# A change to a kernel

A Trainium2 kernel in raw Bass. Each change is traced through the code before it is run; then its result is given, and at the end why.

## The inputs

From the reference program:

~~~python
kernel_name = 'mk_adj_resnorm_d1_adj_r2_fb550d'
_drawn_inputs = setup_inputs
def setup_inputs(seed: int=0):
    np.random.seed(seed)
    _w = jnp.asarray
    def _rec_inputs():
        import jax
        import jax.numpy as jnp
        _gk = jax.random.key(seed)
        x = 7.22e-05 + 1 * jax.random.normal(jax.random.fold_in(_gk, 1), (2048, 512), jnp.float32)
        _w = (1.0 + jnp.arange(2048, dtype=jnp.float32)) ** (-0.5)
        _w = _w / _w.mean()
        _pij = jnp.clip(0.000976562 * _w[:, None] * _w[None, :], 0.0, 1.0)
        _a = jax.random.uniform(jax.random.fold_in(_gk, 2), (2048, 2048)) < _pij
        _a = jnp.logical_or(_a, jnp.swapaxes(_a, -1, -2))
        _a = jnp.logical_or(_a, jnp.eye(2048, dtype=bool))
        _af = _a.astype(jnp.float32)
        _d = jnp.maximum(_af.sum(-1), 1.0) ** (-0.5)
        _af = _af * _d[..., :, None] * _d[..., None, :]
        adj = _af
        return (x, adj)
    x, adj = _rec_inputs()
    def _L0_gnn_setup():
        import jax, jax.numpy as jnp
        import numpy as np
        N = 4096
        D = 512
        def adjacent_mat(adj):
            adj = adj + jnp.eye(adj.shape[0], dtype=adj.dtype)
            deg = jnp.sum(adj, axis=1)
            dinv = jnp.where(deg > 0, deg ** (-0.5), 0.0).astype(adj.dtype)
            return dinv[:, None] * adj * dinv[None, :]
        key = jax.random.key(seed)
        k1, k2 = jax.random.split(key)
        x = jax.random.normal(k1, (N, D), dtype=jnp.float32)
        Coefficient2 = 1e-08 * jnp.ones((N, N), dtype=jnp.float32)
        A = jax.random.uniform(k2, (N, N), dtype=jnp.float32)
        return {'x': x, 'Coefficient2': Coefficient2, 'A': A}
    _L0_gnn_all = _L0_gnn_setup()
    _L0_gnn_in = {k: v for k, v in _L0_gnn_all.items() if k in ()}
    del _L0_gnn_all
    return {'x': x, 'adj': adj}
def setup_inputs(seed=0):
    import zlib
    import numpy as np
    out = dict(_drawn_inputs(seed))
    spreads = {}
    factors = {}
    for name, (base, spread) in spreads.items():
        noise = np.random.default_rng([zlib.crc32(name.encode()), seed]).standard_normal(out[name].shape)
        drawn = base * np.exp(spread * noise) if base else spread * noise
        out[name] = jnp.asarray(drawn.astype(out[name].dtype))
    for name, factor in factors.items():
        out[name] = (out[name] * factor).astype(out[name].dtype)
    return out
~~~

## The kernel

This version passes the check below.

~~~python
def build(nc, x, adj, out):
    from contextlib import ExitStack
    import concourse.bass as bass
    from concourse import mybir
    F32, F32R, BF16 = mybir.dt.float32, mybir.dt.float32r, mybir.dt.bfloat16
    ALU = mybir.AluOpType
    ACT = mybir.ActivationFunctionType
    AX = mybir.AxisListType
    P = 128
    N, D = x.shape
    NB = N // P
    G = 4
    NR = NB - G
    CB = 4
    NC = NB // CB
    DEPTH = 4
    LOTS = 6
    FIRST_M, CS_AFTER, CS_MID = 1, 1, 3
    LEFT = [3, 3, 3, 3, 4, 4] + [5] * (NB - 6)
    FIRST_SUM, FIRST_HIGH, FIRST_LOW = {0: (0, 1), 1: (3,)}, {0: (0, 1), 1: (2, 3)}, {1: (1,), 2: (2, 3)}
    U_ORDER = [0, 1, 2, 3, 4, 5, 6, 7, 8, 9, 11, 12, 14, 15, 10, 13]
    U_HIGH = {(14, 0): 2, (14, 1): 2, (15, 0): 2}
    U_EARLY = 2
    U_VECTOR = (7, 9, 11)
    PANEL1_AFTER = 13
    LATE = 4
    EPS = 1e-5
    TINY = 1e-30
    F = 4
    S = 32
    NS = P // S
    NT = NB // NS
    SPAN = N // NS
    a_rows_strips = adj.rearrange("(m u q) (s c) -> m s q u c", u=NS, q=S, c=SPAN)
    a_cols_strips = adj.rearrange("(s t b) (m c) -> m s b t c", s=NS, b=S, c=P)
    a_rows = adj.rearrange("(b p) n -> b p n", p=P)
    a_cols = adj.rearrange("(k p) (m c) -> m p k c", p=P, c=P)
    x_rows = x.rearrange("(b p) d -> b p d", p=P)
    out_rows = out.rearrange("(b p) d -> b p d", p=P)
    ctx = ExitStack()
    with ctx:
        place = [16640]
        def at(name, shape, dt, offset):
            return nc.alloc_sbuf_tensor_at(name, shape, dt, offset=offset)
        def sb(name, shape, dt):
            size = F
            for n in shape[1:]:
                size *= n
            offset = place[0]
            place[0] += -(-size // 32) * 32
            return at(name, shape, dt, offset), offset
        def sem(name):
            return ctx.enter_context(nc.semaphore(name))
        u_hi, u_hi_at = sb("u_hi", [P, NB, D], F32R)
        u_lo, u_lo_at = sb("u_lo", [P, NB, D], F32R)
        u_raw = at("u_raw", [P, NB, D], F32, u_lo_at)
        UT = NB // 2
        un = at("un", [P, 2, D], F32, u_hi_at + UT * D * F)
        un_lo = at("un_lo", [P, 3, D], F32R, u_hi_at + (UT + 2) * D * F)
        un_hi = at("un_hi", [P, 3, D], F32R, u_hi_at + (UT + 5) * D * F)
        z, z_at = sb("z", [P, 2, NB, D], F32R)
        z_hi, z_lo = z[:, 0], z[:, 1]
        z_hi_at, z_lo_at = z_at, z_at + NB * D * F
        w0_hi = at("w0_hi", [P, LOTS, G, P], F32R, z_hi_at)
        w0_lo = at("w0_lo", [P, LOTS, G, P], F32R, z_lo_at)
        x_slots = [at(f"x_slots{h}", [P, 2, D], F32, where + LOTS * G * P * F) for h, where in
                   enumerate((z_hi_at, z_lo_at))]
        x_in = [x_slots[h][:, n] for h in range(2) for n in range(2)]
        rows_x = at("rows_x", [P, DEPTH - 2, NB, P], F32, z_hi_at + NB // 2 * D * F)
        cols_x = at("cols_x", [P, DEPTH - 2, NB, P], F32, z_lo_at + NB // 2 * D * F)
        w_hi, w_hi_at = sb("w_hi", [P, 2, NB, P], F32R)
        w_lo, w_lo_at = sb("w_lo", [P, 2, NB, P], F32R)
        at_first = at("at_first", [P, NB, P], F32, w_lo_at + NB * P * F)
        junk = at("junk", [P, 2, NB, P], BF16, w_hi_at + NB * P * F)
        rows, _ = sb("rows", [P, 2, NB, P], F32)
        cols, _ = sb("cols", [P, 2, NB, P], F32)
        row_strips = [rows[:, h].rearrange("p b c -> p (b c)").rearrange("p (u c) -> p u c", c=SPAN) for h in range(2)]
        col_acc, col_acc_at = sb("col_acc", [P, NB, P], F32)
        z_raw = at("z_raw", [P, 2, 2, D], F32R, col_acc_at)
        x_res = at("x_res", [P, 2, D], F32, col_acc_at)
        y_out = at("y_out", [P, 2, D], F32, col_acc_at + 2 * D * F)
        ident, _ = sb("ident", [P, P], F32)
        ident2, _ = sb("ident2", [P, P], F32)
        ones, _ = sb("ones", [P, 1], F32)
        mhalf, _ = sb("mhalf", [P, 1], F32)
        row_sum, _ = sb("row_sum", [P, 2, NB], F32)
        deg_part, _ = sb("deg_part", [P, NB], F32)
        deg, _ = sb("deg", [P, NB], F32)
        deg_pos, _ = sb("deg_pos", [P, NB], F32)
        deg_safe, _ = sb("deg_safe", [P, NB], F32)
        deg_pow, _ = sb("deg_pow", [P, NB], F32)
        dinv, _ = sb("dinv", [P, NB], F32)
        dinv_half, _ = sb("dinv_half", [P, NB], F32)
        stats, _ = sb("stats", [P, 2, 6], F32)
        mean_var, _ = sb("mean_var", [P, 2, 2], F32)
        var_eps, _ = sb("var_eps", [P, 2], F32)
        rstd, _ = sb("rstd", [P, 2], F32)
        ps = ctx.enter_context(nc.psum_tensor("ps", [P, 8, CB * P], F32))
        acc0 = [ps[:, m] for m in range(G)]
        tp = [ps[:, n].rearrange("p (b c) -> p b c", c=P) for n in (G, G + 1)]
        csum = ps[:, G + 2]
        acc = [ps[:, G + 3], ps[:, G + 2]]
        s_const = sem("constants_made")
        s_ident = sem("ident_made")
        s_rx = [sem(f"row_and_x_loaded{s}") for s in range(4)]
        s_c = [sem(f"col_part_loaded{s}") for s in range(4)]
        s_r0 = [sem(f"row0_half_loaded{h}") for h in range(2)]
        s_c0 = [sem(f"col0_half_loaded{h}") for h in range(2)]
        s_x0 = sem("x0_loaded")
        s_t0 = sem("g0_transposed")
        s_diag0 = sem("g0_diag_added")
        s_add0 = sem("g0_chunk_added")
        s_hi0 = sem("g0_hi_ready")
        s_lo0 = sem("g0_lo_ready")
        s_hiw = sem("g0_mirror_hi_ready")
        s_rsum = sem("row_summed")
        s_cnext = sem("col_acc_next_made")
        s_cmid = sem("col_acc_near_made")
        s_cacc = sem("col_acc_made")
        s_ones = sem("col_sum_in_psum")
        s_dpart = sem("deg_part_made")
        s_deg = sem("deg_made")
        s_safe = sem("deg_safe_made")
        s_pos = sem("deg_pos_made")
        s_pow = sem("deg_pow_made")
        s_dinv = sem("dinv_made")
        s_dhalf = sem("dinv_half_made")
        s_uh = sem("u_hi_ready")
        s_ul = sem("u_lo_ready")
        s_prod = sem("g0_step_done")
        s_used = sem("g0_u_used")
        s_row = [sem(f"row_loaded{s}") for s in range(2)]
        s_col = [sem(f"col_loaded{s}") for s in range(2)]
        s_row2 = [sem(f"row_loaded_again{s}") for s in range(2)]
        s_xres = [sem(f"xres_loaded{s}") for s in range(2)]
        s_out = [sem(f"out_stored{s}") for s in range(2)]
        s_un = sem("u_made")
        s_ustrip = [sem(f"u_in_strips{s}") for s in range(2)]
        s_uhs = sem("u_strips_hi_ready")
        s_uls = sem("u_strips_lo_ready")
        s_ulv = sem("u_strips_lo_ready_v")
        s_zstrip = [sem(f"z_in_strips{s}") for s in range(2)]
        s_at = sem("at_made")
        s_tr = sem("row0_transposed")
        s_evac = sem("row0_copied")
        s_diag = sem("diag_added")
        s_w = sem("w_summed")
        s_hi = sem("hi_ready")
        s_lo = sem("lo_ready")
        s_mm = sem("panel_done")
        s_zh = sem("z_hi_ready")
        s_zl = sem("z_lo_ready")
        s_zlast = sem("z_lo_of_last_ready")
        s_res = sem("residual_added")
        s_stat = sem("stats_made")
        s_var = sem("var_made")
        s_veps = sem("var_eps_made")
        s_rstd = sem("rstd_made")
        s_y = sem("y_normalised")
        block = ctx.enter_context(nc.Block())
        def piece(t, k, b0, b1):
            slot, shift = k % DEPTH, 0
            if k >= NB - DEPTH:
                slot, shift = 2 + k % 2, k - DEPTH * ((k - NB + DEPTH) // 2)
            of = ((rows, cols), (rows_x, cols_x))[slot // 2][t]
            return of[:, slot % 2, b0 - shift:b1 - shift, :]
        def chunks_of(k):
            return [(b, min(b + CB, NB)) for b in range(k, NB, CB)]
        def mirrored(k):
            return NR <= k < NB - 1
        def chunk_at(k):
            return sum(len(chunks_of(j)) + mirrored(j) for j in range(k))
        def chunk_end(k):
            return chunk_at(k) + len(chunks_of(k))
        def row_x_count(k):
            return 32 * (k // 4 + (k % 4 > 0))
        def col_count(k):
            return 16 * (k // 4 + (k % 4 > 0))
        def pieces_of(k):
            cs = chunks_of(k)
            if len(cs) == 1:
                return [(k, NB, chunk_end(k))]
            first = (len(cs) + 1) // 2
            return [(k, cs[first - 1][1], chunk_at(k) + first), (cs[first][0], NB, chunk_end(k))]
        def pieces_end(k):
            return sum(len(pieces_of(j)) for j in range(k + 1))
        HALF = NB // 2
        @block.sync
        def _(sp):
            def load_first():
                for h in range(2):
                    sp.dma_start(rows[:, 0, HALF * h:HALF * h + HALF].rearrange("p b c -> p (b c)"),
                                 a_rows[0, :, HALF * h * P:(HALF * h + HALF) * P]).then_inc(s_r0[h], 16)
                for h in range(2):
                    b = max(1, HALF * h)
                    sp.dma_start(piece(1, 0, b, HALF * h + HALF), a_cols[0, :, b:HALF * h + HALF]).then_inc(s_c0[h], 16)
                sp.dma_start(x_in[0], x_rows[0]).then_inc(s_x0, 16)
            def load_step(k):
                if k >= DEPTH:
                    sp.wait_ge(s_t0, chunk_end(k - DEPTH))
                if DEPTH <= k < NB - DEPTH:
                    sp.wait_ge(s_rsum, pieces_end(k - DEPTH))
                    sp.wait_ge(s_cacc, k - DEPTH + 1)
                    sp.wait_ge(s_lo0, k - DEPTH + 1)
                sp.dma_start(piece(0, k, k, NB).rearrange("p b c -> p (b c)"),
                             a_rows[k, :, k * P:N]).then_inc(s_rx[k % 4], 16)
                if k == DEPTH:
                    sp.wait_ge(s_lo, NC)
                if k < NB - 1:
                    sp.dma_start(piece(1, k, k + 1, NB), a_cols[k, :, k + 1:NB]).then_inc(s_c[k % 4], 16)
                if k >= 4:
                    sp.wait_ge(s_ul, k - 3)
                    sp.wait_ge(s_un, k - 3)
                sp.dma_start(x_in[k % 4], x_rows[k]).then_inc(s_rx[k % 4], 16)
            def place_of(k):
                return S * (k // NT), NS * (k % NT)
            def u_to_strips(k):
                part, tile = place_of(k)
                sp.wait_ge(s_un, k + 1)
                for a in range(NS):
                    sp.dma_start(u_raw[part:part + S, tile + a], un[S * a:S * a + S, k % 2]).then_inc(s_ustrip[k % 2], 16)
            def z_to_strips(n, m):
                part, tile = place_of(m)
                if m < NR:
                    sp.wait_ge(s_zl, m + 1)
                else:
                    sp.wait_ge(s_zlast, m - NR + 1)
                for a in range(NS):
                    sp.dma_start(z[part:part + S, :, tile + a].bitcast(F32), z_raw[S * a:S * a + S, n % 2].bitcast(F32)).then_inc(
                        s_zstrip[n % 2], 16)
            def load_row_strips(m, slot, signal):
                for s in range(NS):
                    sp.dma_start(row_strips[slot][S * s:S * s + S], a_rows_strips[m, s]).then_inc(signal, 16)
            def load_col_strips(p):
                for s in range(NS):
                    sp.dma_start(cols[S * s:S * s + S, p % 2], a_cols_strips[p, s]).then_inc(s_col[p % 2], 16)
            def slot_free(k):
                sp.wait_ge(s_t0, chunk_end(k))
                sp.wait_ge(s_rsum, pieces_end(k))
                sp.wait_ge(s_cacc, k + 1)
                sp.wait_ge(s_lo0, k + 1)
            load_first()
            for k in range(1, NB):
                if k >= LATE:
                    u_to_strips(k - LATE)
                load_step(k)
                if k == PANEL1_AFTER:
                    slot_free(NB - 2 * DEPTH)
                    load_row_strips(1, 0, s_row[0])
                    slot_free(NB - 2 * DEPTH + 1)
                    load_col_strips(1)
                elif k == PANEL1_AFTER + 1:
                    load_col_strips(2)
            for k in range(NB - LATE, NB):
                u_to_strips(k)
            sp.wait_ge(s_at, NC)
            load_row_strips(2, 0, s_row[0])
            made = [0, NR, NR + 1, 1, 2, NR + 2, NR + 3] + list(range(3, NR))
            def next_row(p):
                sp.wait_ge(s_at, NC * p)
                load_row_strips(p + 1, 0, s_row[0])
            def next_col(p):
                sp.wait_ge(s_lo, NC * p + NC)
                load_col_strips(p + 2)
            next_col(1)
            next_row(2)
            for n in range(3):
                z_to_strips(n, made[n])
            next_col(2)
            z_to_strips(3, made[3])
            next_row(3)
            z_to_strips(4, made[4])
            next_col(3)
            z_to_strips(5, made[5])
            next_row(4)
            z_to_strips(6, made[6])
            next_col(4)
            z_to_strips(7, made[7])
            for p in range(5, NR - 1):
                next_row(p)
                if p < NR - 2:
                    next_col(p)
                z_to_strips(p + G - 1, p - 1)
            sp.wait_ge(s_at, NC * (NR - 1))
            load_row_strips(0, 0, s_row2[0])
            sp.wait_ge(s_w, NC * NR)
            load_row_strips(1, 1, s_row2[1])
            z_to_strips(NB - 2, NR - 2)
            z_to_strips(NB - 1, NR - 1)
            sp.wait_ge(s_zstrip[0], 64 * (NB // 2))
            for j in range(2):
                sp.dma_start(x_res[:, j], x_rows[j]).then_inc(s_xres[j], 16)
            def next_panel(q, j):
                sp.wait_ge(s_at, NC * (NR + q))
                load_row_strips(q + 2, j, s_row2[j])
                sp.wait_ge(s_res, q + 1)
                sp.dma_start(x_res[:, j], x_rows[q + 2]).then_inc(s_xres[j], 16)
                store(q, j)
            def store(q, j):
                sp.wait_ge(s_y, q + 1)
                sp.dma_start(out_rows[q], y_out[:, j]).then_inc(s_out[j], 16)
            with sp.Fori(0, NB // 2 - 1) as i:
                for j in range(2):
                    next_panel(2 * i + j, j)
            for j in range(2):
                store(NB - 2 + j, j)
            for j in range(2):
                sp.wait_ge(s_out[j], 16 * (NB // 2))
        @block.gpsimd
        def _(pool):
            nc.gpsimd.memset(ones[:], 1.0).then_inc(s_const, 1)
            nc.gpsimd.memset(ident[:], 0.0).then_inc(s_const, 1)
            nc.gpsimd.memset(ident2[:], 0.0).then_inc(s_const, 1)
            nc.gpsimd.memset(mhalf[:], -0.5).then_inc(s_const, 1)
            nc.gpsimd.memset(col_acc[:], 0.0).then_inc(s_const, 1)
            pool.wait_ge(s_const, 5)
            for t, v in ((ident, 1.0), (ident2, 2.0)):
                nc.gpsimd.affine_select(out=t[:], in_=t[:], compare_op=ALU.not_equal, fill=v, base=0,
                                        pattern=[[-1, P]], channel_multiplier=1).then_inc(s_ident, 1)
            def invert_root(k):
                pool.wait_ge(s_safe, k + 1)
                nc.gpsimd.tensor_tensor(deg_pow[:, k:k + 1], deg_safe[:, k:k + 1], mhalf[:],
                                        ALU.pow).then_inc(s_pow, 1)
                pool.wait_ge(s_pow, k + 1)
                pool.wait_ge(s_pos, k + 1)
                nc.gpsimd.tensor_tensor(dinv[:, k:k + 1], deg_pow[:, k:k + 1], deg_pos[:, k:k + 1],
                                        ALU.mult).then_inc(s_dinv, 1)
            def accumulate(k, b0, b1, chunks, signal):
                pool.wait_ge(s_add0, chunks)
                return nc.gpsimd.tensor_tensor(col_acc[:, b0:b1], col_acc[:, b0:b1], piece(0, k, b0, b1),
                                               ALU.add).then_inc(signal, 1)
            def u_low_strips(n):
                t = U_ORDER[n]
                pool.wait_ge(s_uhs, n + 1)
                nc.gpsimd.tensor_tensor(u_lo[:, t], u_raw[:, t], u_hi[:, t], ALU.subtract).then_inc(s_uls, 1)
            def add_identity(p):
                s, tile = p // NT, NS * (p % NT)
                pool.wait_ge(s_col[p % 2], 64 * ((p + 1) // 2))
                for a in range(NS):
                    diag = cols[:, p % 2, tile + a, S * a:S * a + S]
                    last = nc.gpsimd.tensor_tensor(diag, diag, ident2[:, S * s:S * s + S], ALU.add)
                last.then_inc(s_diag, 1)
            for k in range(NB):
                n = chunk_at(k)
                b = k + 2
                if k < NB - 1:
                    if k >= 1:
                        pool.wait_ge(s_cacc, k)
                    accumulate(k, k + 1, b, n + 1, s_cnext)
                if len(chunks_of(k)) > 2:
                    b = k + 2 * CB
                    accumulate(k, k + 2, b, n + 2, s_cmid)
                invert_root(k)
                if b < NB:
                    accumulate(k, b, NB, chunk_end(k), s_cacc)
                if k == NR + 1:
                    add_identity(1)
                if k == NB - 2:
                    for n in range(U_EARLY):
                        u_low_strips(n)
            for n in range(U_EARLY, NB):
                if n not in U_VECTOR:
                    u_low_strips(n)
                if n == UT:
                    add_identity(2)
            for p in range(3, NR):
                add_identity(p)
            def rstd_of(q, j):
                pool.wait_ge(s_veps, q + 1)
                nc.gpsimd.tensor_tensor(rstd[:, j:j + 1], var_eps[:, j:j + 1], mhalf[:], ALU.pow).then_inc(s_rstd, 1)
            with pool.Fori(0, NB // 2) as i:
                for j in range(2):
                    rstd_of(2 * i + j, j)
        @block.tensor
        def _(pe):
            def passes(out_, hi, lo, mov_hi, mov_lo, first, last):
                nc.tensor.matmul(out_, hi, mov_hi, start=first, stop=False)
                nc.tensor.matmul(out_, hi, mov_lo, start=False, stop=False)
                return nc.tensor.matmul(out_, lo, mov_hi, start=False, stop=last)
            def transposes(bank, src, s):
                for b in range(src.shape[1]):
                    last = nc.tensor.transpose(tp[bank][:, b], src[:, b], ident[:])
                last.then_inc(s, 1)
            def transpose_chunk(k, n, b0, b1):
                if n < 2:
                    pe.wait_ge(s_evac, n + NC - 1)
                else:
                    pe.wait_ge(s_add0, n - 1)
                if k == 0:
                    pe.wait_ge(s_c0[(b1 - 1) // HALF], 16)
                elif b0 == k:
                    pe.wait_ge(s_rx[k % 4], row_x_count(k))
                    if k < NB - 1:
                        pe.wait_ge(s_c[k % 4], col_count(k))
                for b in range(b0, b1):
                    src = piece(0 if b == k else 1, k, b, b + 1)[:, 0]
                    last = nc.tensor.transpose(tp[n % 2][:, b - b0], src, ident[:])
                last.then_inc(s_t0, 1)
            def mirror_step(k):
                n = chunk_end(k)
                pe.wait_ge(s_add0, n)
                transposes(n % 2, piece(0, k, k + 1, NB), s_t0)
            def col_sums(k):
                pe.wait_ge(s_cnext, k)
                pe.wait_ge(s_deg, k)
                nc.tensor.matmul(csum[:, k:k + 1], col_acc[:, k], ones[:], start=True, stop=True).then_inc(s_ones, 1)
            def multiply0(k, m):
                if m == 0:
                    pe.wait_ge(s_ul, k + 1)
                    pe.wait_ge(s_lo0, k + 1)
                    if k > NR:
                        pe.wait_ge(s_add0, chunk_end(k - 1) + 1)
                if m < G:
                    last = passes(acc0[m], w0_hi[:, k % LOTS, m], w0_lo[:, k % LOTS, m], un_hi[:, k % 3], un_lo[:, k % 3],
                                  k == 0, k == NB - 1)
                    if m == G - 1:
                        last.then_inc(s_prod, 1)
                else:
                    pe.wait_ge(s_lo, k // CB + 1)
                    last = passes(acc[0], w_hi[:, 0, k], w_lo[:, 0, k], un_hi[:, k % 3], un_lo[:, k % 3],
                                  k == 0, k == NB - 1)
                    last.then_inc(s_mm if k == NB - 1 else s_used, 1)
            pe.wait_ge(s_ident, 2)
            for c in range(NC):
                pe.wait_ge(s_r0[CB * c // HALF], 16)
                if c >= 2:
                    pe.wait_ge(s_evac, c - 1)
                transposes(c % 2, rows[:, 0, CB * c:CB * c + CB], s_tr)
            left_over = []
            for k in range(NB):
                if k >= 1 and mirrored(k - 1):
                    mirror_step(k - 1)
                for n, (b0, b1) in enumerate(chunks_of(k)):
                    if n >= FIRST_M and left_over:
                        multiply0(*left_over.pop(0))
                    transpose_chunk(k, chunk_at(k) + n, b0, b1)
                    if 1 <= k < NR and n == min(CS_AFTER, len(chunks_of(k)) - 1):
                        col_sums(k)
                if k >= 1:
                    left_over += [(k - 1, m) for m in range(G + 1)]
                while len(left_over) > LEFT[k]:
                    if k >= NR and len(left_over) == LEFT[k] + CS_MID:
                        col_sums(k)
                    multiply0(*left_over.pop(0))
            for k, m in left_over:
                multiply0(k, m)
            for m in range(G + 1):
                multiply0(NB - 1, m)
            def multiply(g, j, mov_hi, mov_lo, tile_ready=lambda n: None, order=range(NB)):
                chunks = 0
                for n, t in enumerate(order):
                    if t // CB >= chunks:
                        chunks = t // CB + 1
                        pe.wait_ge(s_lo, NC * g + chunks)
                    tile_ready(n)
                    last = passes(acc[j], w_hi[:, j, t], w_lo[:, j, t], mov_hi[:, t], mov_lo[:, t],
                                  n == 0, n == NB - 1)
                last.then_inc(s_mm, 1)
            def u_ready(n):
                by_vector = sum(m <= n for m in U_VECTOR)
                if n in U_VECTOR:
                    pe.wait_ge(s_ulv, by_vector)
                else:
                    pe.wait_ge(s_uls, n + 1 - by_vector)
            multiply(1, 1, u_hi, u_lo, u_ready, U_ORDER)
            with pe.Fori(0, NR // 2 - 1) as i:
                for j in range(2):
                    p = 2 * i + 2 + j
                    pe.wait_ge(s_zl, p - 1)
                    multiply(p, j, u_hi, u_lo)
            def z_ready(t):
                if t % NS == 0:
                    n = NB - NT + t // NS
                    for m in (n, n - 1):
                        pe.wait_ge(s_zstrip[m % 2], 64 * (m // 2 + 1))
            pe.wait_ge(s_zl, NR - 1)
            multiply(NR, 0, z_hi, z_lo, z_ready)
            pe.wait_ge(s_zl, NR)
            multiply(NR + 1, 1, z_hi, z_lo)
            with pe.Fori(1, NB // 2) as i:
                for j in range(2):
                    q = 2 * i + j
                    pe.wait_ge(s_res, q - 1)
                    multiply(NR + q, j, z_hi, z_lo)
        @block.scalar
        def _(act):
            for c in range(NC):
                act.wait_ge(s_tr, c + 1)
                nc.scalar.activation(at_first[:, CB * c:CB * c + CB], tp[c % 2], ACT.Copy).then_inc(s_evac, 1)
            def high_first(c):
                act.wait_ge(s_w, c + 1)
                nc.scalar.activation(w_hi[:, 0, CB * c:CB * c + CB], cols[:, 0, CB * c:CB * c + CB],
                                     ACT.Copy).then_inc(s_hi, 1)
            u_tiles = iter(U_ORDER)
            def u_high_strips(count):
                for _ in range(count):
                    t = next(u_tiles)
                    k = NB - NT + t // NS
                    for n in (k, k - 1):
                        act.wait_ge(s_ustrip[n % 2], 64 * (n // 2 + 1))
                    if t >= UT:
                        act.wait_ge(s_ustrip[1], 64 * (NB // 2))
                        last = {11: 14, 14: 14, 12: 15, 15: 15, 10: NB, 13: NB}.get(t)
                        if last == NB:
                            act.wait_ge(s_prod, NB)
                            act.wait_ge(s_mm, 1)
                        elif last:
                            act.wait_ge(s_used, last)
                    nc.scalar.activation(u_hi[:, t], u_raw[:, t], ACT.Copy).then_inc(s_uhs, 1)
            def high1_chunk(p, j, c):
                act.wait_ge(s_w, NC * p + c + 1)
                nc.scalar.activation(w_hi[:, j, CB * c:CB * c + CB], cols[:, j, CB * c:CB * c + CB],
                                     ACT.Copy).then_inc(s_hi, 1)
            def high1(p, j):
                for c in range(NC):
                    high1_chunk(p, j, c)
            for k in range(NB):
                if k >= 1 and mirrored(k - 1):
                    j = k - 1
                    act.wait_ge(s_t0, chunk_end(j) + 1)
                    act.wait_ge(s_prod, NB - LOTS)
                    nc.scalar.activation(w0_hi[:, k % LOTS:k % LOTS + NB - k, j - NR], tp[chunk_end(j) % 2][:, 0:NB - k],
                                         ACT.Copy).then_inc(s_hiw, 1)
                if k >= 2:
                    act.wait_ge(s_rsum, pieces_end(k - 2))
                for t, (b0, b1, chunks) in enumerate(pieces_of(k)):
                    if k < NR:
                        act.wait_ge(s_add0, chunks)
                    else:
                        act.wait_ge(s_diag0, k - NR + 1)
                    nc.scalar.activation(junk[:, k % 2, b0:b1], piece(0, k, b0, b1), ACT.Copy,
                                         accum_out=row_sum[:, t, k:k + 1]).then_inc(s_rsum, 1)
                if k >= LOTS:
                    act.wait_ge(s_prod, k - LOTS + 1)
                b = max(k, NR)
                nc.scalar.activation(w0_hi[:, k % LOTS, b - NR:G], piece(0, k, b, NB), ACT.Copy).then_inc(s_hi0, 1)
                u_high_strips(U_HIGH.get((k, 0), 0))
                if k == NB - 1:
                    high1_chunk(1, 1, 0)
                if k == 0:
                    act.wait_ge(s_x0, 16)
                act.wait_ge(s_dinv, k + 1)
                if k >= 3:
                    act.wait_ge(s_used, k - 2)
                nc.scalar.activation(un_hi[:, k % 3], x_in[k % 4], ACT.Copy, scale=dinv[:, k:k + 1]).then_inc(s_uh, 1)
                if k >= 2:
                    act.wait_ge(s_ustrip[k % 2], 64 * (k // 2))
                nc.scalar.activation(un[:, k % 2], x_in[k % 4], ACT.Copy, scale=dinv[:, k:k + 1]).then_inc(s_un, 1)
                u_high_strips(U_HIGH.get((k, 1), 0))
                for c in FIRST_HIGH.get(k, ()):
                    high_first(c)
            def z_high(n, m, src, j):
                if not isinstance(n, int) or n >= 2:
                    act.wait_ge(s_zstrip[j], 64 * z_round(n))
                nc.scalar.activation(z_raw[:, j, 0], src, ACT.Copy, scale=dinv_half[:, bass.ds(m, 1)]).then_inc(s_zh, 1)
            def z_round(n):
                return n // 2
            u_high_strips(2)
            for c in range(1, NC):
                high1_chunk(1, 1, c)
            u_high_strips(NB - 8)
            act.wait_ge(s_prod, NB)
            act.wait_ge(s_mm, 1)
            act.wait_ge(s_dhalf, 1)
            z_high(0, 0, acc[0], 0)
            z_high(1, NR, acc0[0], 1)
            high1(2, 0)
            def z_after(p, i, j):
                act.wait_ge(s_mm, p + 1)
                act.wait_ge(s_zstrip[j], 64 * (i + G // 2))
                nc.scalar.activation(z_raw[:, j, 0], acc[j], ACT.Copy,
                                     scale=dinv_half[:, bass.ds(p, 1)]).then_inc(s_zh, 1)
            z_high(2, NR + 1, acc0[1], 0)
            act.wait_ge(s_mm, 2)
            z_high(3, 1, acc[1], 1)
            high1(3, 1)
            act.wait_ge(s_mm, 3)
            z_high(4, 2, acc[0], 0)
            z_high(5, NR + 2, acc0[2], 1)
            high1(4, 0)
            z_high(6, NR + 3, acc0[3], 0)
            z_after(3, 1, 1)
            with act.Fori(2, NR // 2 - 1) as i:
                for j in range(2):
                    p = 2 * i + j
                    act.wait_ge(s_mm, p)
                    high1(p + 1, 1 - j)
                    z_after(p, i, j)
            act.wait_ge(s_mm, NR - 2)
            high1(NR - 1, 1)
            z_after(NR - 2, NR // 2 - 1, 0)
            def high2(q, j):
                act.wait_ge(s_mm, NR + q - 1)
                for c in range(NC):
                    act.wait_ge(s_at, NC * (NR - 1 + q) + c + 1)
                    nc.scalar.activation(w_hi[:, j, CB * c:CB * c + CB], cols[:, j, CB * c:CB * c + CB],
                                         ACT.Copy).then_inc(s_hi, 1)
            high2(0, 0)
            z_after(NR - 1, NR // 2 - 1, 1)
            high2(1, 1)
            with act.Fori(1, NB // 2) as i:
                for j in range(2):
                    high2(2 * i + j, j)
        @block.vector
        def _(dve):
            dve.wait_ge(s_ident, 2)
            def add(out_, a, b, s):
                return nc.vector.tensor_tensor(out_, a, b, ALU.add).then_inc(s, 1)
            def degrees(k):
                two = len(pieces_of(k)) == 2
                made, signal = (deg_part, s_dpart) if two else (deg, s_deg)
                dve.wait_ge(s_rsum, pieces_end(k) - two)
                if k == 0:
                    nc.vector.tensor_scalar(made[:, 0:1], row_sum[:, 0, 0:1], 0.5, None, ALU.mult).then_inc(signal, 1)
                else:
                    dve.wait_ge(s_ones, k)
                    nc.vector.tensor_scalar(made[:, k:k + 1], csum[:, k:k + 1], row_sum[:, 0, k:k + 1], 0.5, ALU.add,
                                            ALU.mult).then_inc(signal, 1)
                if two:
                    dve.wait_ge(s_rsum, pieces_end(k))
                    dve.wait_ge(s_dpart, k + 1)
                    nc.vector.tensor_scalar(deg[:, k:k + 1], row_sum[:, 1, k:k + 1], 0.5, deg_part[:, k:k + 1],
                                            ALU.mult, ALU.add).then_inc(s_deg, 1)
                dve.wait_ge(s_deg, k + 1)
                one = 1.0 if k < NR else 0.0
                nc.vector.tensor_scalar(deg_safe[:, k:k + 1], deg[:, k:k + 1], one, TINY, ALU.add,
                                        ALU.max).then_inc(s_safe, 1)
                nc.vector.tensor_scalar(deg_pos[:, k:k + 1], deg[:, k:k + 1], -one, None, ALU.is_gt).then_inc(s_pos, 1)
            def u_low(k):
                dve.wait_ge(s_uh, k + 1)
                nc.vector.scalar_tensor_tensor(un_lo[:, k % 3], x_in[k % 4], dinv[:, k:k + 1], un_hi[:, k % 3], ALU.mult,
                                               ALU.subtract).then_inc(s_ul, 1)
            def low(g, j, c, src):
                dve.wait_ge(s_hi, NC * g + c + 1)
                nc.vector.tensor_tensor(w_lo[:, j, CB * c:CB * c + CB], src, w_hi[:, j, CB * c:CB * c + CB],
                                        ALU.subtract).then_inc(s_lo, 1)
            def transpose_chunk(c, source, target):
                nc.vector.transpose(target[:, CB * c:CB * c + CB].rearrange("p t (u q) -> p u t q", q=S),
                                    source[:, :, P * c:P * c + P].rearrange("p u (t q) -> p u t q", q=S)
                                    ).then_inc(s_at, 1)
            def panel1(p, j):
                def sum_chunk(c):
                    dve.wait_ge(s_at, NC * (p - 1) + c + 1)
                    add(cols[:, j, CB * c:CB * c + CB], rows[:, 1, CB * c:CB * c + CB],
                        cols[:, j, CB * c:CB * c + CB], s_w)
                def low_chunk(c):
                    low(p, j, c, cols[:, j, CB * c:CB * c + CB])
                dve.wait_ge(s_row[0], 64 * p)
                dve.wait_ge(s_w, NC * p)
                transpose_chunk(0, row_strips[0], rows[:, 1])
                transpose_chunk(1, row_strips[0], rows[:, 1])
                yield
                dve.wait_ge(s_diag, p + 1)
                sum_chunk(0)
                transpose_chunk(2, row_strips[0], rows[:, 1])
                sum_chunk(1)
                yield
                transpose_chunk(3, row_strips[0], rows[:, 1])
                sum_chunk(2)
                low_chunk(0)
                sum_chunk(3)
                yield
                for c in range(1, NC):
                    low_chunk(c)
            def whole(pieces):
                for _ in pieces:
                    pass
            def sum_first(c):
                b = CB * c
                if c == 0:
                    dve.wait_ge(s_add0, 1)
                    add(cols[:, 0, 0], rows[:, 0, 0], ident2[:], s_diag)
                    b = 1
                dve.wait_ge(s_evac, c + 1)
                add(cols[:, 0, b:CB * c + CB], at_first[:, b:CB * c + CB], cols[:, 0, b:CB * c + CB], s_w)
            first_pieces = panel1(1, 1)
            for k in range(NB):
                if k >= 1 and mirrored(k - 1):
                    dve.wait_ge(s_hiw, k - NR)
                    nc.vector.tensor_tensor(w0_lo[:, k % LOTS:k % LOTS + NB - k, k - 1 - NR], tp[chunk_end(k - 1) % 2][:, 0:NB - k],
                                            w0_hi[:, k % LOTS:k % LOTS + NB - k, k - 1 - NR], ALU.subtract).then_inc(s_add0, 1)
                if k == 1:
                    dve.wait_ge(s_x0, 16)
                    u_low(0)
                    low(0, 0, 0, cols[:, 0, 0:CB])
                if k >= 1:
                    dve.wait_ge(s_rx[k % 4], row_x_count(k))
                n = chunk_at(k)
                for t, (b0, b1) in enumerate(chunks_of(k)):
                    dve.wait_ge(s_t0, n + 1)
                    w = piece(0, k, b0, b1)
                    add(w, tp[n % 2][:, 0:b1 - b0], w, s_add0)
                    n += 1
                    if k >= 2 and t == min(1, len(chunks_of(k)) - 1):
                        u_low(k - 1)
                if k >= NR:
                    diag = piece(0, k, k, k + 1)[:, 0]
                    dve.wait_ge(s_add0, n)
                    add(diag, diag, ident2[:], s_diag0)
                for c in FIRST_LOW.get(k, ()):
                    low(0, 0, c, cols[:, 0, CB * c:CB * c + CB])
                for c in FIRST_SUM.get(k, ()):
                    sum_first(c)
                degrees(k)
                if k == 0:
                    sum_first(2)
                b = max(k, NR)
                dve.wait_ge(s_hi0, k + 1)
                nc.vector.tensor_tensor(w0_lo[:, k % LOTS, b - NR:G], piece(0, k, b, NB),
                                        w0_hi[:, k % LOTS, b - NR:G], ALU.subtract).then_inc(s_lo0, 1)
                if k > NR:
                    if k == NR + 1:
                        dve.wait_ge(s_col[1], 64)
                    next(first_pieces)
            u_low(NB - 1)
            dve.wait_ge(s_dinv, NB)
            nc.vector.tensor_scalar(dinv_half[:], dinv[:], 0.5, None, ALU.mult).then_inc(s_dhalf, 1)
            def z_low(n, m, src, j, signal=s_zl):
                dve.wait_ge(s_zh, n + 1)
                nc.vector.scalar_tensor_tensor(z_raw[:, j, 1], src, dinv_half[:, bass.ds(m, 1)], z_raw[:, j, 0],
                                               ALU.mult, ALU.subtract).then_inc(signal, 1)
            whole(first_pieces)
            for n in U_VECTOR:
                t = U_ORDER[n]
                dve.wait_ge(s_uhs, n + 1)
                nc.vector.tensor_tensor(u_lo[:, t], u_raw[:, t], u_hi[:, t], ALU.subtract).then_inc(s_ulv, 1)
            second = panel1(2, 0)
            next(second)
            next(second)
            z_low(0, 0, acc[0], 0)
            z_low(1, NR, acc0[0], 1, s_zlast)
            whole(second)
            z_low(2, NR + 1, acc0[1], 0, s_zlast)
            third = panel1(3, 1)
            next(third)
            next(third)
            z_low(3, 1, acc[1], 1)
            whole(third)
            z_low(4, 2, acc[0], 0)
            fourth = panel1(4, 0)
            next(fourth)
            next(fourth)
            z_low(5, NR + 2, acc0[2], 1, s_zlast)
            whole(fourth)
            z_low(6, NR + 3, acc0[3], 0, s_zlast)
            z_low(G + 3, 3, acc[1], 1)
            with dve.Fori(2, NR // 2 - 1) as i:
                for j in range(2):
                    p = 2 * i + j
                    whole(panel1(p + 1, 1 - j))
                    z_low(G + p, p, acc[j], j)
            whole(panel1(NR - 1, 1))
            z_low(NB - 2, NR - 2, acc[0], 0)
            def panel2(q, i, j):
                def low_chunk(c):
                    low(NR + q, j, c, cols[:, j, CB * c:CB * c + CB])
                dve.wait_ge(s_row2[j], 64 * i + 64)
                dve.wait_ge(s_lo, NC * (NR + q - 1))
                transpose_chunk(0, row_strips[j], cols[:, j])
                for c in range(1, NC):
                    transpose_chunk(c, row_strips[j], cols[:, j])
                    low_chunk(c - 1)
                low_chunk(NC - 1)
            def finish(q, i, j, again):
                dve.wait_ge(s_xres[j], 16 * i + 16)
                if again:
                    dve.wait_ge(s_out[j], 16 * i)
                dve.wait_ge(s_mm, NR + q + 1)
                add(y_out[:, j], acc[j], x_res[:, j], s_res)
                dve.wait_ge(s_res, q + 1)
                nc.vector.bn_stats(stats[:, j], y_out[:, j]).then_inc(s_stat, 1)
                dve.wait_ge(s_ident, 2)
                dve.wait_ge(s_stat, q + 1)
                nc.vector.bn_aggr(mean_var[:, j], stats[:, j]).then_inc(s_var, 1)
                dve.wait_ge(s_var, q + 1)
                nc.vector.tensor_scalar(var_eps[:, j:j + 1], mean_var[:, j, 1:2], EPS, None, ALU.add).then_inc(s_veps, 1)
                dve.wait_ge(s_rstd, q + 1)
                nc.vector.tensor_scalar(y_out[:, j], y_out[:, j], mean_var[:, j, 0:1], rstd[:, j:j + 1],
                                        ALU.subtract, ALU.mult).then_inc(s_y, 1)
            panel2(0, 0, 0)
            z_low(NB - 1, NR - 1, acc[1], 1)
            panel2(1, 0, 1)
            finish(0, 0, 0, False)
            panel2(2, 1, 0)
            finish(1, 0, 1, False)
            with dve.Fori(1, NB // 2 - 1) as i:
                for j in range(2):
                    q = 2 * i + j
                    panel2(q + 1, i + j, 1 - j)
                    finish(q, i, j, True)
            panel2(NB - 1, NB // 2 - 1, 1)
            finish(NB - 2, NB // 2 - 1, 0, True)
            finish(NB - 1, NB // 2 - 1, 1, True)
def kernel(x, adj):
    import numpy as np
    import concourse.bacc as bacc
    from concourse import mybir
    from concourse.bass_utils import run_bass_kernel_spmd
    nc = bacc.Bacc("TRN2", target_bir_lowering=False, num_devices=1)
    arrays = {"x": np.ascontiguousarray(x), "adj": np.ascontiguousarray(adj)}
    aps = [nc.dram_tensor(n, a.shape, mybir.dt.float32, kind="ExternalInput").ap() for n, a in arrays.items()]
    out = nc.dram_tensor("out", arrays["x"].shape, mybir.dt.float32, kind="ExternalOutput").ap()
    build(nc, *aps, out)
    return run_bass_kernel_spmd(nc, [arrays], core_ids=[0]).results[0]["out"]
~~~

## The check

Each version is built for the chip and then run in the instruction-level simulator with its race detector on. The run must end, and the outputs must be finite and agree with the reference within bounds. A version can fail by a data race, a semaphore race, a deadlock, NaN or inf, wrong values, a read of memory that it has not written, or a refusal by the build. The simulator fills memory that was never written with NaN and refuses most reads of bytes that still belong to an earlier tile. The race detector takes semaphore waits and drains, with what follows from them, as order. Queue order serves between TensorE's matmuls and transposes, except in the row-tile case below; on another engine it does not order a compute instruction's write after an earlier compute instruction's read, whatever the distance. It also counts as data races, when nothing orders them, two engines on one PSUM bank and 32-partition quadrant, reads included; two matmuls from different row tiles of one tiling mode into one bank and quadrant; and two Pool instructions in which different Q7 cores both read or both write the same 16 partitions, the cores being counted from each operand's start partition. A wait on an engine's compute instruction covers its earlier compute instructions. Most reads of SBUF or PSUM bytes last written under another tensor's name are refused, padding included.

## Change 1, to the kernel above

~~~diff
--- before.py
+++ after.py
@@ -19,7 +19,7 @@
     LEFT = [3, 3, 3, 3, 4, 4] + [5] * (NB - 6)
     FIRST_SUM, FIRST_HIGH, FIRST_LOW = {0: (0, 1), 1: (3,)}, {0: (0, 1), 1: (2, 3)}, {1: (1,), 2: (2, 3)}
     U_ORDER = [0, 1, 2, 3, 4, 5, 6, 7, 8, 9, 11, 12, 14, 15, 10, 13]
-    U_HIGH = {(14, 0): 2, (14, 1): 2, (15, 0): 2}
+    U_HIGH = {(14, 0): 1, (15, 0): 2}
     U_EARLY = 2
     U_VECTOR = (7, 9, 11)
     PANEL1_AFTER = 13
@@ -638,7 +638,7 @@
                 nc.vector.transpose(target[:, CB * c:CB * c + CB].rearrange("p t (u q) -> p u t q", q=S),
                                     source[:, :, P * c:P * c + P].rearrange("p u (t q) -> p u t q", q=S)
                                     ).then_inc(s_at, 1)
-            def panel1(p, j):
+            def panel1(p, j, behind=False):
                 def sum_chunk(c):
                     dve.wait_ge(s_at, NC * (p - 1) + c + 1)
                     add(cols[:, j, CB * c:CB * c + CB], rows[:, 1, CB * c:CB * c + CB],
@@ -655,9 +655,12 @@
                 transpose_chunk(2, row_strips[0], rows[:, 1])
                 sum_chunk(1)
                 yield
+                if not behind:
+                    low_chunk(0)
                 transpose_chunk(3, row_strips[0], rows[:, 1])
                 sum_chunk(2)
-                low_chunk(0)
+                if behind:
+                    low_chunk(0)
                 sum_chunk(3)
                 yield
                 for c in range(1, NC):
@@ -673,7 +676,7 @@
                     b = 1
                 dve.wait_ge(s_evac, c + 1)
                 add(cols[:, 0, b:CB * c + CB], at_first[:, b:CB * c + CB], cols[:, 0, b:CB * c + CB], s_w)
-            first_pieces = panel1(1, 1)
+            first_pieces = panel1(1, 1, True)
             for k in range(NB):
                 if k >= 1 and mirrored(k - 1):
                     dve.wait_ge(s_hiw, k - NR)
~~~

### Trace

1. Hunks in order.
   - `U_HIGH` changes from `{(14,0):2,(14,1):2,(15,0):2}` to `{(14,0):1,(15,0):2}`. It touches Activation's `u_hi` tiles and the counts of `s_uhs`.
   - `panel1` gains `behind=False`.
   - `low_chunk(0)` moves ahead of `transpose_chunk(3, ...)` when `behind` is false, and stays after `sum_chunk(2)` when it is true. It touches `w_lo`, `s_hi`, `s_lo`.
   - `first_pieces = panel1(1, 1, True)` keeps panel 1 in the old order.

2. Hunk 1, the count. `u_tiles = iter(U_ORDER)` holds 16 tiles, and each trip of `u_high_strips` takes one and increments `s_uhs` by 1. The callers are the two `U_HIGH.get` lines in the k loop, `u_high_strips(2)` after it, and `u_high_strips(NB - 8)`, which is 8. Before: 2+2+2+2+8 = 16. After: 1+2+2+8 = 13. Neither later call appears in the diff, and nothing else calls the function. So `s_uhs` ends at 13, and `U_ORDER[13:]`, that is tiles 15, 10 and 13, never get a `u_hi` write.

3. Does Pool get stuck earlier, at its early tiles? At k = 14 Pool runs `u_low_strips(0)` and `(1)`, waiting for `s_uhs` >= 1 and >= 2. Activation supplies 1 at (14,0), and its next two at (15,0). Before (15,0) Activation needs at k = 14 `s_dinv` >= 15, which `invert_root(14)` gives before Pool's early tiles. At k = 15 it needs `s_diag0` >= 4 and `s_prod` >= 10, which come from Vector and TensorE. TensorE's `col_sums(15)` needs `s_cnext` >= 15, incremented by Pool at k = 14 before the tiles. Vector's second part of panel 1 needs `s_diag` >= 2, from `add_identity(1)` at k = 13. `s_ustrip` for tiles 1 and 2 needs source blocks 12 and 11, whose `s_un` counts come from Activation's k = 12 and 11 trips. None of these needs Pool beyond the blocked wait, so (15,0) raises the count to 3 and Pool goes on.

4. Who waits on the missing counts? Pool's later loop is `for n in range(U_EARLY, NB)`, skipping 7, 9 and 11, with `pool.wait_ge(s_uhs, n + 1)`. For n = 2 the wait is 3; n = 8 waits 9, then runs `add_identity(2)`; n = 12 waits 13, just met. For n = 13 the wait is `s_uhs` >= 14, against a final 13. Pool stops there. Vector's tiles 7, 9 and 11 need 8, 10 and 12, so Vector passes.

5. Is there any other producer of `s_uhs`? The only increment is the `.then_inc(s_uhs, 1)` in `u_high_strips`. Activation leaves that section after 13 tiles, so the fourteenth never comes.

6. What else stalls? `s_uls` reaches 13 − 3 = 10. In `multiply(1, 1, ...)`, `u_ready(13)` asks for `n + 1 - by_vector` = 14 − 3 = 11. TensorE halts inside panel 1, so `s_mm` stays at 1, raised by `multiply0(15, 4)`. Activation passes `act.wait_ge(s_mm, 1)` and later halts at `act.wait_ge(s_mm, 2)`. Pool's `add_identity(3)` lies behind its stuck wait, so panel 3 lacks its diagonal too. The stores never happen, and SyncE cannot finish.

7. Hunks 2 and 3: does the moved `low_chunk(0)` add a cycle of its own? For panel 2 it waits `s_hi` >= 9; `high1_chunk(2, 0, 0)` waits `s_w` >= 9, raised by `sum_chunk(0)`, issued one part earlier. The `z_high(0)` and `z_high(1)` ahead of it skip `s_zstrip`, since n < 2. For panel 3, `z_high(3)` needs 64 on `s_zstrip[1]`, which rests on `z_low(1)`, ahead of panel 3 on Vector. No cycle is seen.

8. Does the move race on `w_lo[:, j]`? `low` reads `w_hi` after `s_hi`, and Activation writes that `w_hi` half only after the `s_mm` wait for its former panel, so TensorE has finished with both halves. Panel 1, where `at_first` shares bytes with `w_lo[:, 1]`, keeps its order under `True`.

9. Could something fail before the stall? The 13 tiles taken keep their waits: tile 14 has `s_used` >= 14, tile 12 has 15, and both have `s_ustrip[1]` >= 512. The z strips overwriting `w0_hi` and `x_slots` still follow Activation's `s_prod` >= 16 and `s_mm` >= 1 waits. No unordered access shows up.

10. Weighing: the reorder in `panel1` looks sound. The tile total of 13 against 16 leaves Pool's wait for 14 unmet on every schedule, and TensorE behind it. The forecast is a run that never ends.

Verdict before the run: it deadlocks (chance of passing: 2 in 100).

### Result

The version deadlocked.

~~~text
DeadlockException: Deadlock detected!
simulate(): machine quiescent with 35 timeline(s) still parked — deadlock:
  core 0 I-1500: parked on SemWait { wait: SyncWait { sync_type: semaphore, id: 151, ant_name: Some("u_strips_lo_ready"), wait_mode: sem_ge_imm, wait_value: Some(11), wait_reg: None }, receive_overhead_ns: 29 }
  core 0 I-2177: parked on SemWait { wait: SyncWait { sync_type: semaphore, id: 162, ant_name: Some("panel_done"), wait_mode: sem_ge_imm, wait_value: Some(2), wait_reg: None }, receive_overhead_ns: 4 }
  core 0 I-2748: parked on SemWait { wait: SyncWait { sync_type: semaphore, id: 158, ant_name: Some("diag_added"), wait_mode: sem_ge_imm, wait_value: Some(4), wait_reg: None }, receive_overhead_ns: 11 }
  core 0 I-337: parked on SemWait { wait: SyncWait { sync_type: semaphore, id: 164, ant_name: Some("z_lo_ready"), wait_mode: sem_ge_imm, wait_value: Some(2), wait_reg: None }, receive_overhead_ns: 0 }
[cut]
~~~

## Trying a fix

Step 2 found the fault: 13 tiles converted out of 16. Step 6 accounts for three of the printed parked waits: `u_strips_lo_ready` 11, `panel_done` 2 and `diag_added` 4; the message is cut. `U_HIGH` now hands out 3 tiles, so the final `u_high_strips` call must take 11.

~~~diff
--- before.py
+++ after.py
@@ -559,5 +559,5 @@
             for c in range(1, NC):
                 high1_chunk(1, 1, c)
-            u_high_strips(NB - 8)
+            u_high_strips(NB - 5)
             act.wait_ge(s_prod, NB)
             act.wait_ge(s_mm, 1)
~~~

The trips become 1 + 2 + 2 + 11 = 16, so `s_uhs` reaches 16 and Pool's last three tiles raise `s_uls` to 13. Tiles 15, 10 and 13 keep their `s_used`, `s_prod` and `s_mm` waits, all met by TensorE before `multiply(1, 1, ...)`. The remaining risk is the earlier `low_chunk(0)` in panels 3 and later, hidden so far; its `s_hi` wait needs only `sum_chunk(0)` and older `z` stores, so a pass is likely. Chance of passing: 93 in 100.

The patched version passed the check.

The pass confirms that 1 + 2 + 2 + 11 = 16 trips meet every wait; the patched version was not run on a chip. It cures the fault and gives up no part of the change, though no run tested the `panel1` hunk alone. "Must take 11" is too strong: `u_high_strips(5)` in the middle also totals 16. The moved `low_chunk(0)` does not need "only" those two: in panel 3 `high1(3, 1)` also follows `act.wait_ge(s_mm, 2)`.

## Why change 1 failed

The rule comes from the code: each `u_high_strips` trip takes one tile of `U_ORDER` and increments `s_uhs` by 1, so the calls must total `NB` = 16. Before the change the three sources held 6 + 2 + 8 = 16. On a chip (not run) the wait is equally unmeetable; the Trainium skill's page on debugging hangs lists unsatisfiable semaphore waits as a usual cause.

The trace in hindsight. Step 2 decided it, and steps 4 and 6 followed the shortfall to the waits that stayed parked; these three steps hold, except that step 4's "tiles 7, 9 and 11" are places in `U_ORDER`, and place 11 holds tile 12. The printed part of the message does not show Pool's own wait for 14 on `s_uhs`; that link rests on the code, and the printed wait for 11 on `u_strips_lo_ready` agrees with it. The patched version keeps the whole change, the `panel1` reorder with `behind` included, so its simulator pass closes the doubts of steps 7 and 8 for the checker; nothing about that reorder is shown on a chip.

To carry over. When a table of early work counts is changed, add up the trips of every call that draws from the same iterator, including the unchanged remainder call with a fixed constant, and compare the total with the highest semaphore value waited for.
